# A change to a kernel

A Trainium2 kernel in raw Bass. Each change is traced through the code before it is run; then its result is given, and at the end why.

## The inputs

From the reference program:

~~~python
kernel_name = 'mk_prb_d1_jaxref_r8_5e9536'
~~~

The reference program's inputs, by name, type and shape:

~~~text
L0_attn_x: float32 [8, 512, 256]
L0_attn_W_cq: float32 [256, 128]
L0_attn_q_scale: float32 [128]
L0_attn_W_dq_nope: float32 [128, 2048]
L0_attn_W_dq_rope: float32 [128, 1024]
L0_attn_W_ckv: float32 [256, 64]
L0_attn_kv_scale: float32 [64]
L0_attn_W_dk_nope: float32 [64, 2048]
L0_attn_W_dv: float32 [64, 2048]
L0_attn_W_krope: float32 [256, 64]
L0_attn_W_o: float32 [2048, 256]
L0_ffn_gate_w: float32 [256, 32]
L0_ffn_wg: float32 [32, 256, 96]
L0_ffn_wu: float32 [32, 256, 96]
L0_ffn_wd: float32 [32, 96, 256]
L0_ffn_sg: float32 [256, 192]
L0_ffn_su: float32 [256, 192]
L0_ffn_sd: float32 [192, 256]
~~~

## The kernel

This version passes the check below. Parts that the changes do not touch are left out, as marked.

~~~python
from contextlib import ExitStack
import concourse.bass as bass
from concourse import mybir
F32 = mybir.dt.float32
F32R = mybir.dt.float32r
BF16 = mybir.dt.bfloat16
I32 = mybir.dt.int32
U8 = mybir.dt.uint8
ALU = mybir.AluOpType
ACT = mybir.ActivationFunctionType
AX = mybir.AxisListType
P = 128
B, S, H = 8, 512, 256
TT = S // P
KC = H // P
NH, NOPE, ROPE, VD = 16, 128, 64, 128
# ... lines 17 to 23 left out
HB = B // 2
# ... lines 25 to 37 left out
PT_AT = [0, 512, 1024, 896]
PT_W = 1280
# ... lines 40 to 45 stand in the diff
    if dve is not None:
        dve.wait_ge(hi_sem, hi_value)
        dve.tensor_tensor(lo, src, hi.bitcast(F32), ALU.subtract).then_inc(lo_sem, 1)
def product3(pe, out, lhs, rhs, first, last, **kw):
    (lh, ll), (rh, rl) = lhs, rhs
    pe.matmul(out, lh, rh, start=first, stop=False, **kw)
    pe.matmul(out, lh, rl, start=False, stop=False, **kw)
    return pe.matmul(out, ll, rh, start=False, stop=last, **kw)
def build(nc, x, wc, wqr, nopeT, dkT, dvT, wo, qscale, kvscale, rope, route_row, tile_no, wgu, wd, sgu, sd, out):
    with ExitStack() as top:
        def sem(name):
            return top.enter_context(nc.semaphore(name))
        def dram(name, shape, dt=F32):
            return nc.dram_tensor(name, shape, dt, kind="Internal").ap()
        xn_dram = dram("xn_dram", (NT, P, H))
# ... lines 61 to 67 stand in the diff
        sorted_y = dram("sorted_y", (NTILE * P, H))
        tile_expert = dram("tile_expert", (2, GSORT), U8)
        def sb(name, shape, dt=F32):
            return top.enter_context(nc.sbuf_tensor(name, shape, dt))
# ... lines 72 to 77 left out
        mask = sb("mask_add", [P, S])
        done = HeadsDone(sem)
        owner_stored = sem("owner_stored")
        ps = top.enter_context(nc.psum_tensor("ps", [P, 8, 512], F32))
        with ExitStack() as ctx:
            attention(nc, ctx, sem, x, wc, wqr, nopeT, dkT, dvT, wo, qscale, kvscale, rope, route_row, tile_no, sgu, sd,
                      xn_dram, base_dram, nqt_dram, nkv_dram, kt_dram, wq_dram, wvo_dram, sorted_x, tile_expert,
                      comb, slot_of, slot_top, slot_no, ident, owner, owner_stored, mask, done, ps)
        with ExitStack() as ctx:
            last = LastHeads(nc, ctx, sem)
            experts(nc, sem, last, rope, nqt_dram, kt_dram, nkv_dram, wq_dram, wvo_dram, done,
                    wgu, wd, sorted_x, sorted_y, tile_expert, base_dram,
                    comb, slot_of, slot_top, slot_no, ident, owner_stored, ps, out)
            heads_last(nc, ctx, sem, last, mask, nqt_dram, nkv_dram, base_dram, sorted_y,
                       slot_no, ident, done, ps, out)
def attention(nc, ctx, sem, x, wc, wqr, nopeT, dkT, dvT, wo, qscale, kvscale, rope, route_row, tile_no, sgu, sd,
              xn_dram, base_dram, nqt_dram, nkv_dram, kt_dram, wq_dram, wvo_dram, sorted_x, tile_expert,
              comb, slot_of, slot_top, slot_no, ident, owner, owner_stored, mask, done, ps):
    def sb(name, shape, dt=F32):
# ... lines 97 to 103 stand in the diff
    nkv = [sb(f"f_nkv{i}", [P, TT, KVR]) for i in range(2)]
    x_res = sb("f_x_res", [P, TT, H])
# ... lines 106 to 118 left out
    earlier = latents(nc.sbuf_tensor("earlier", [P, P], BF16))
# ... lines 120 to 122 left out
    loaded = sem("weights_loaded")
# ... lines 124 to 131 left out
    with ExitStack() as pctx:
# ... lines 133 to 143 left out
        with nc.Block() as block:
            @block.sync
            def _(sp):
# ... lines 147 to 152 left out
                for dst, src in ((wc_sb, wc), (rope_sb, rope), (sgu_sb, sgu), (sd_sb, sd)):
                    sp.dma_start(dst[:], src).then_inc(loaded, 16)
                sp.dma_start(kvs_bc[:], kvscale.rearrange("(a r) -> a r", a=1).to_broadcast([P, KVR]))\
                  .then_inc(loaded, 16)
                sp.dma_start(route_c[:], route_row.to_broadcast([P, NSTEP + NE * NE])).then_inc(loaded, 16)
                sp.dma_start(tile_c[:], tile_no).then_inc(loaded, 16)
# ... lines 159 to 164 left out
                sp.wait_ge(loaded, 7 * 16)
            @block.gpsimd
            def _(pool):
# ... lines 168 to 181 left out
            def _(pe):
# ... lines 183 to 193 left out
            def _(act):
# ... lines 195 to 199 left out
            def _(dve):
# ... lines 201 to 210 left out
    with lctx:
        project(nc, lctx, sem, x_t, x_in, x_loaded, XBUF, wc_sb, sgu_sb, sd_sb, kvs_bc, kt_s, rope_sb, minus_half, ident, comb, ps,
                xn_dram, base_dram, nqt_dram, nkv_dram, kt_dram, tile_expert, zeros, zero_part, zeros_stored, EARLY,
                route_c, tile_c, earlier, every, slot_of, slot_top, slot_no, owner, owner_stored, nqt, nkv, x_res, done)
    heads_first(nc, ctx, sem, nqt, nkv, x_res, wq_s, wvo_s, kt_s, rope_sb, ident, mask, ps,
                nqt_dram, nkv_dram, wq_dram, wvo_dram, base_dram, xn_dram, sorted_x, slot_no, zeros, done)
def project(nc, ctx, sem, x_t, x_in, x_loaded, XBUF, wc_sb, sgu_sb, sd_sb, kvs_bc, kt_s, rope_sb, minus_half, ident, comb, ps,
            xn_dram, base_dram, nqt_dram, nkv_dram, kt_dram, tile_expert, zeros, zero_part, zeros_stored, EARLY,
            route_c, tile_c, earlier, every, slot_of, slot_top, slot_no, owner, owner_stored, f_nqt, f_nkv, x_res, done):
    def sb(name, shape, dt=F32):
        return ctx.enter_context(nc.sbuf_tensor(name, shape, dt))
# ... lines 222 to 227 left out
    xnt = [sb(f"xnt{i}", [P, KC, S]) for i in range(2)]
# ... lines 229 to 240 left out
    kb = sb("kb", [P, TT, ROPE])
# ... lines 242 to 247 stand in the diff
    top8 = sb("top8", [P, TT, 8])
# ... lines 249 to 263 left out
    turn_ps = ps[:, 0, :]
    at_ps = [ps[0:k, 1, first:first + P] for first, k in CHUNKS]
# ... lines 266 to 272 stand in the diff
    gu_ready, silu_done, act_ready = sem("sh_gu_ready"), sem("sh_silu"), sem("sh_act_ready")
# ... lines 274 to 280 left out
    kt_stored, owner_turned, owner_ready = sem("kt_stored"), sem("owner_turned"), sem("owner_ready")
# ... lines 282 to 294 left out
    with nc.Block() as block:
        @block.sync
        def _(sp):
# ... lines 298 to 305 left out
            def store_latents(i):
# ... lines 307 to 313 stand in the diff
                    store_latents(i - 1)
# ... lines 315 to 325 left out
            for i in range(B):
# ... lines 327 to 333 stand in the diff
                sp.dma_start(f_nkv[i][:], nkv_dram[0]).then_inc(done.nkv_loaded[i], 16)
            sp.dma_start(x_res[:], base_t[0]).then_inc(done.xres_loaded, 16)
# ... lines 336 to 343 left out
        def _(pool):
# ... lines 345 to 357 left out
        def _(pe):
# ... lines 359 to 451 left out
        def _(act):
            def tokens_copy(i, kc):
                act.wait_ge(xt_ready, KC * i + kc + 1)
                act.activation(xnt[i % 2][:, kc, :], turn_ps, ACT.Copy).then_inc(xt_copied, 1)
            def first():
                for kc in range(KC):
                    tokens_copy(0, kc)
# ... lines 459 to 465 stand in the diff
                for k, (first, w) in enumerate(((0, QR), (CKV, KVR))):
# ... lines 467 to 471 left out
            def turned(i, t):
                act.wait_ge(at_ready, TT * i + t + 1)
                for c, (_, k) in enumerate(CHUNKS):
                    ins = act.activation(at[0:k, c, :], at_ps[c], ACT.Copy)
                ins.then_inc(at_copied, 1)
            def body(i, j):
# ... lines 478 to 498 left out
                act.activation(nqt[:, 0, :], turn_ps, ACT.Copy).then_inc(nk_hi, 1)
                act.wait_ge(kp_ready, i + 1)
                act.wait_ge(nkv_stored, 16 * i + 16)
                act.activation(nkv[:], kp[:, :, 0:KVR], ACT.Copy).then_inc(nkv_ready, 1)
# ... lines 503 to 506 left out
        def _(dve):
# ... lines 508 to 521 left out
            def layer_norm_apply(i):
# ... lines 523 to 526 left out
                for t in range(TT):
                    dve.tensor_scalar(xn[:, t, :], x_in[i % XBUF][:, t, :], mv[i % 2][:, t, 0:1], rstd[:, t:t + 1],
                                      ALU.subtract, ALU.mult).then_inc(xn_ready, 1)
# ... lines 530 to 541 left out
            def latents(i):
# ... lines 543 to 552 left out
                dve.wait_ge(kp_parts, i + 1)
                dve.tensor_tensor(kp[:, :, KVR:P], ka[:], kb[:], ALU.add)
# ... lines 555 to 561 stand in the diff
                ins.then_inc(gate_chain, 1)
                dve.wait_ge(gate_chain, 1 + GATE_CHAIN * i + step)
# ... lines 564 to 666 left out
class HeadsDone:
    def __init__(self, sem):
        self.nqt_loaded = [sem(f"nqt_loaded{i}") for i in range(2)]
        self.nkv_loaded = [sem(f"nkv_loaded{i}") for i in range(2)]
# ... lines 671 to 676 stand in the diff
        self.lat_hi, self.lat_lo = sem("lat_hi"), sem("lat_lo")
        self.acc_ready, self.res_added, self.res_stored = sem("acc_ready"), sem("res_added"), sem("res_stored")
def heads_first(nc, ctx, sem, nqt, nkv, x_res, wq_s, wvo_s, kt_s, rope_sb, ident, mask, ps,
                nqt_dram, nkv_dram, wq_dram, wvo_dram, base_dram, xn_dram, sorted_x, slot_no, zeros, done):
    def sb(name, shape, dt=F32):
        return ctx.enter_context(nc.sbuf_tensor(name, shape, dt))
# ... lines 683 to 689 left out
    carrier = sb("f_carrier", [P, ROWS])
# ... lines 691 to 697 stand in the diff
    spread = sb("f_spread", [P, 2, TT, 2, KVR])
    one = sb("f_one", [P, 1])
    prob = sb("f_prob", [P, 2, TT, S])
    pt = sb("f_pt", [P, 2, PT_ALL])
    lat = sb("f_lat", [P, 2, S])
    lat_s = [sb("f_lat_hi", [P, NP_, S], F32R), sb("f_lat_lo", [P, NP_, S], F32R)]
    q_ps = ps[:, 0:2, :].rearrange("p b (t h c) -> p (b t) h c", t=2, h=2)
    qt_ps = [ps[:, 0, :], ps[:, 1, :]]
# ... lines 706 to 708 left out
    norms = pt[:, :, PT_W:PT_ALL]
# ... lines 710 to 716 stand in the diff
    lat_hi, lat_lo = done.lat_hi, done.lat_lo
    acc_ready, res_added, res_stored = done.acc_ready, done.res_added, done.res_stored
# ... lines 719 to 727 left out
    class Batches:
        def __init__(self, now, last, following):
            self.now, self.last, self.following = now, last, following
        def back(self, g, lag):
            if 0 <= g - lag < NH:
                return self.now, g - lag
            return None if g >= NH + lag or self.last is None else (self.last, g - lag + NH)
# ... lines 735 to 738 left out
        def piece(self, g):
            p, par = divmod(g, 2)
            if par == 0 and p in (QUART - 2, QUART - 1) and self.last is not None:
                return self.last, 1, p - QUART + 2
            if par == 0 and p in (NP_ - 2, NP_ - 1):
                return self.now, 0, p - NP_ + 2
            return None
# ... lines 746 to 759 left out
    with nc.Block() as block:
        @block.sync
        def _(sp):
# ... lines 763 to 765 left out
            def during(b):
                sp.wait_ge(q_ready, NP_ * b + QUART)
                sp.dma_start(nqt[0][:].bitcast(F32), nqt_dram[b + 1]).then_inc(nqt_loaded[0], 16)
# ... lines 769 to 771 left out
                sp.dma_start(nqt[1][:].bitcast(F32), nqt_dram[b + 1]).then_inc(nqt_loaded[1], 16)
# ... lines 773 to 795 left out
        def _(pool):
# ... lines 797 to 806 left out
            def latent_lo(b, q):
                pool.wait_ge(lat_hi, NP_ * b + q + 1)
                pool.tensor_tensor(lat_s[1][:, q, :], lat[:, q % 2, :], lat_s[0][:, q, :].bitcast(F32),
                                   ALU.subtract).then_inc(lat_lo, 1)
# ... lines 811 to 831 left out
        def _(pe):
# ... lines 833 to 838 stand in the diff
                    if t == 2 and after_piece is not None:
                        pe.wait_ge(res_added, after_piece)
                    mm = product3(pe, q_ps[:, t], [nqt[p // QUART][:, i, t * P:(t + 1) * P] for i in range(2)],
# ... lines 842 to 844 left out
            def queries_turn(b, p):
                pe.wait_ge(q_abs, NP_ * b + p + 1)
                pe.wait_ge(q_done, NP_ * b + p + 1)
                for i in range(2):
                    for t in range(TT):
                        mm = pe.transpose(qt_ps[i][:, t * P:(t + 1) * P], qp[:, t, i, :], ident[:])
                    mm.then_inc(qt_ready, 1)
            def scores(b, g, k):
                qt = Q_ORDER[k]
                if k == 0:
                    pe.wait_ge(qt_lo, NH * b + g + 1)
                if not (isinstance(b, int) and unit(b, g, k) < 2):
# ... lines 857 to 864 stand in the diff
                    if not (isinstance(b, int) and b == 0 and g == 0):
# ... lines 866 to 876 left out
                if now is not None:
                    b, g = now
                    for qt in range(TT):
                        pe.wait_ge(exp_done, unit(b, g, Q_ORDER.index(qt)) + 1)
                        for kt in range(qt + 1):
                            at = PT_AT[kt] + (qt - kt) * P
                            mm = pe.transpose(pt_ps[:, at:at + P], prob[:, g % 2, qt, kt * P:(kt + 1) * P], ident[:])
                if now is not None or before is not None:
                    mm.then_inc(pt_ready, 1)
            def values(b, p):
# ... lines 887 to 893 left out
                for kt in range(TT):
                    w = S - kt * P
                    for par in range(2):
                        mm = pe.matmul(o_ps[par * KVR:(par + 1) * KVR, kt * P:S], nkv[half][:, kt, :],
                                       pt[:, par, PT_AT[kt]:PT_AT[kt] + w], start=kt == 0, stop=kt == TT - 1,
                                       skip_group_check=True)
                mm.then_inc(pv_ready, 1)
            def piece(b, rnd, tp, bank_free):
                bank_free()
                pe.wait_ge(lat_lo, NP_ * b + QUART * (rnd + 1))
                for t in range(2):
                    for q in range(QUART * rnd, QUART * (rnd + 1)):
                        rows = slice((2 * tp + t) * P, (2 * tp + t + 1) * P)
                        mm = product3(pe, acc_ps[:, t, :], [a[:, q, rows] for a in lat_s],
                                      [w[:, q, :] for w in wvo_s], t == 0 and q % QUART == 0,
                                      t == 1 and q % QUART == QUART - 1, skip_group_check=True)
                mm.then_inc(acc_ready, 1)
            def step(bt, g):
# ... lines 912 to 918 stand in the diff
                    queries(*bt.next_pair(p), 4 * todo[0] + 2 * todo[1] + todo[2] + 1 if todo else None)
# ... lines 920 to 934 left out
            for tp in range(2):
                piece(HB - 1, 1, tp, lambda: pe.wait_ge(res_added, 4 * (HB - 1) + 2 + tp))
        @block.scalar
        def _(act):
            def queries_latent(b, p):
                act.wait_ge(q_ready, NP_ * b + p + 1)
# ... lines 941 to 947 stand in the diff
                i = g % 2
                act.wait_ge(max_ready, unit(b, g, k) + 1)
                act.activation(prob[:, i, qt, 0:w], prob[:, i, qt, 0:w], ACT.Exp, bias=negmax[:, i, qt:qt + 1],
                               scale=-1.0, accum_out=rowsum[:, g // 2 % 2, i, qt:qt + 1]).then_inc(exp_done, 1)
            def turned(now, before):
# ... lines 953 to 956 left out
                lo, hi = 512 if now is not None else PT_W, PT_W if before is None else PT_ALL
                if before is not None and not (isinstance(b, int) and NH * b + g < 4):
                    act.wait_ge(lat_normed, NP_ * b + g // 2 - 1)
                act.activation(pt[:, g % 2, lo:hi], pt_ps[:, lo:hi], ACT.Copy).then_inc(pt_act, 1)
            def latent_hi(b, q):
                act.wait_ge(lat_normed, NP_ * b + q + 1)
                act.activation(lat_s[0][:, q, :], lat[:, q % 2, :], ACT.Copy).then_inc(lat_hi, 1)
            def step(bt, g):
                p, par = divmod(g, 2)
                nxt = bt.next_pair(p)
                if g < NH and par == 0:
                    t = TILES * bt.now + p
                    if t >= ROWS:
                        act.wait_ge(scattered[t % ROWS], 16 * TOPK * (t // ROWS))
                    act.dma_start(xn_row[t % ROWS][:], xn_dram[t]).then_inc(row_loaded[t % ROWS], 16)
# ... lines 972 to 977 stand in the diff
                    queries_latent(*nxt)
# ... lines 979 to 985 left out
                turned(bt.back(g, 1), bt.back(g, 3))
                if g < NH:
                    exps(bt.now, g, 3)
# ... lines 989 to 994 stand in the diff
            def queries_rope(b, p):
# ... lines 996 to 1002 left out
                dve.wait_ge(q_rope, NP_ * b + p + 1)
                dve.tensor_tensor(qp[:, :, :, KVR:P], qa[:], qb[:], ALU.add).then_inc(q_done, 1)
# ... lines 1005 to 1011 stand in the diff
                w = (qt + 1) * P
                dve.wait_ge(s_ready, unit(b, g, k) + 1)
                at = TT * (g % 2) + k
                dve.memset(carry[:, at:at + 1], 0.0)
                dve.tensor_tensor_reduce(prob[:, i, qt, 0:w], s_ps[k % 2][:, 0:w], mask[:, S - w:S], -1.0, -MASKED,
                                         ALU.add, ALU.min, negmax[:, i, qt:qt + 1]).then_inc(max_ready, 1)
# ... lines 1018 to 1040 left out
            def step(bt, g):
                p, par = divmod(g, 2)
                nxt = bt.next_pair(p)
# ... lines 1044 to 1060 left out
                if nxt and par == 0:
                    queries_rope(*nxt)
# ... lines 1063 to 1073 left out
def heads_last(nc, ctx, sem, last, mask, nqt_dram, nkv_dram, base_dram, sorted_y,
               slot_no, ident, done, ps, out):
    def sb(name, shape, dt=F32):
        return ctx.enter_context(nc.sbuf_tensor(name, shape, dt))
# ... lines 1078 to 1082 left out
    wq_s, wvo_s, rope_sb, kt, nqt, nkv, share = last.wq, last.wvo, last.rope, last.kt, last.nqt, last.nkv, last.share
# ... lines 1084 to 1086 left out
    carrier = sb("l_carrier", [P, 2])
# ... lines 1088 to 1094 stand in the diff
    spread = sb("l_spread", [P, 2, TT, 2, KVR])
    one = sb("l_one", [P, 1])
    prob = sb("l_prob", [P, 2, TT, S])
    pt = sb("l_pt", [P, 2, PT_ALL])
    lat = sb("l_lat", [P, 2, S])
    lat_s = [sb("l_lat_hi", [P, NP_, S], F32R), sb("l_lat_lo", [P, NP_, S], F32R)]
    q_ps = ps[:, 0:2, :].rearrange("p b (t h c) -> p (b t) h c", t=2, h=2)
    qt_ps = [ps[:, 0, :], ps[:, 1, :]]
    s_ps = [ps[:, 2, :], ps[:, 3, :]]
    pt_ps = ps[:, 4:7, :].rearrange("p b n -> p (b n)")
    o_ps = ps[:, 7, :]
    norms = pt[:, :, PT_W:PT_ALL]
# ... lines 1107 to 1113 stand in the diff
    lat_hi, lat_lo = done.lat_hi, done.lat_lo
    acc_ready, res_added, res_stored = done.acc_ready, done.res_added, done.res_stored
# ... lines 1116 to 1126 left out
    class Batches:
        def __init__(self, now, last, following):
            self.now, self.last, self.following = now, last, following
        def back(self, g, lag):
            if 0 <= g - lag < NH:
                return self.now, g - lag
            return None if g >= NH + lag or self.last is None else (self.last, g - lag + NH)
# ... lines 1134 to 1140 left out
        def to_merge(self, g):
            if g == QUART - 1 and self.last is not None:
                return self.last
            return self.now if g == NH + QUART - 1 else None
        def piece(self, g):
            p, par = divmod(g, 2)
            if par == 0 and p in (QUART - 2, QUART - 1) and self.last is not None:
                return self.last, 1, p - QUART + 2
            if par == 0 and p in (NP_ - 2, NP_ - 1):
                return self.now, 0, p - NP_ + 2
            return None
# ... lines 1152 to 1167 left out
    with nc.Block() as block:
        @block.sync
        def _(sp):
# ... lines 1171 to 1176 left out
            def during(b):
                sp.wait_ge(q_ready, NP_ * b + QUART)
                sp.dma_start(nqt[0][:].bitcast(F32), nqt_dram[b + 1]).then_inc(nqt_loaded[0], 16)
# ... lines 1180 to 1182 left out
                sp.dma_start(nqt[1][:].bitcast(F32), nqt_dram[b + 1]).then_inc(nqt_loaded[1], 16)
# ... lines 1184 to 1194 left out
        def _(pool):
# ... lines 1196 to 1202 left out
            def latent_lo(b, q):
                pool.wait_ge(lat_hi, NP_ * b + q + 1)
                pool.tensor_tensor(lat_s[1][:, q, :], lat[:, q % 2, :], lat_s[0][:, q, :].bitcast(F32),
                                   ALU.subtract).then_inc(lat_lo, 1)
# ... lines 1207 to 1226 left out
        def _(pe):
# ... lines 1228 to 1233 stand in the diff
                    pe.wait_ge(last.loaded, 16 * last.LOADS)
                for t in range(TT):
                    if t == 2 and after_piece is not None:
                        pe.wait_ge(res_added, after_piece)
                    mm = product3(pe, q_ps[:, t], [nqt[p // QUART][:, i, t * P:(t + 1) * P] for i in range(2)],
# ... lines 1239 to 1241 left out
            def queries_turn(b, p):
                pe.wait_ge(q_abs, NP_ * b + p + 1)
                pe.wait_ge(q_done, NP_ * b + p + 1)
                for i in range(2):
                    for t in range(TT):
                        mm = pe.transpose(qt_ps[i][:, t * P:(t + 1) * P], qp[:, t, i, :], ident[:])
                    mm.then_inc(qt_ready, 1)
            def scores(b, g, k):
                qt = Q_ORDER[k]
                if k == 0:
                    pe.wait_ge(qt_lo, NH * b + g + 1)
                if not (isinstance(b, int) and unit(b, g, k) < 2):
# ... lines 1254 to 1261 stand in the diff
                    if not (b == HB and g == 0):
# ... lines 1263 to 1273 left out
                if now is not None:
                    b, g = now
                    for qt in range(TT):
                        pe.wait_ge(exp_done, unit(b, g, Q_ORDER.index(qt)) + 1)
                        for kt in range(qt + 1):
                            at = PT_AT[kt] + (qt - kt) * P
                            mm = pe.transpose(pt_ps[:, at:at + P], prob[:, g % 2, qt, kt * P:(kt + 1) * P], ident[:])
                if now is not None or before is not None:
                    mm.then_inc(pt_ready, 1)
            def values(b, p):
# ... lines 1284 to 1290 left out
                for kt in range(TT):
                    w = S - kt * P
                    for par in range(2):
                        mm = pe.matmul(o_ps[par * KVR:(par + 1) * KVR, kt * P:S], nkv[half][:, kt, :],
                                       pt[:, par, PT_AT[kt]:PT_AT[kt] + w], start=kt == 0, stop=kt == TT - 1,
                                       skip_group_check=True)
                mm.then_inc(pv_ready, 1)
            def piece(b, rnd, tp, bank_free):
                bank_free()
                pe.wait_ge(lat_lo, NP_ * b + QUART * (rnd + 1))
                for t in range(2):
                    for q in range(QUART * rnd, QUART * (rnd + 1)):
                        rows = slice((2 * tp + t) * P, (2 * tp + t + 1) * P)
                        mm = product3(pe, acc_ps[:, t, :], [a[:, q, rows] for a in lat_s],
                                      [w[:, q, :] for w in wvo_s], t == 0 and q % QUART == 0,
                                      t == 1 and q % QUART == QUART - 1, skip_group_check=True)
                mm.then_inc(acc_ready, 1)
            def step(bt, g):
# ... lines 1309 to 1315 stand in the diff
                    queries(*bt.next_pair(p), 4 * todo[0] + 2 * todo[1] + todo[2] + 1 if todo else None)
# ... lines 1317 to 1331 left out
            for tp in range(2):
                piece(B - 1, 1, tp, lambda: pe.wait_ge(res_added, 4 * (B - 1) + 2 + tp))
        @block.scalar
        def _(act):
# ... lines 1336 to 1343 left out
            def queries_latent(b, p):
                act.wait_ge(q_ready, NP_ * b + p + 1)
# ... lines 1346 to 1352 stand in the diff
                i = g % 2
                act.wait_ge(max_ready, unit(b, g, k) + 1)
                act.activation(prob[:, i, qt, 0:w], prob[:, i, qt, 0:w], ACT.Exp, bias=negmax[:, i, qt:qt + 1],
                               scale=-1.0, accum_out=rowsum[:, g // 2 % 2, i, qt:qt + 1]).then_inc(exp_done, 1)
            def turned(now, before):
# ... lines 1358 to 1361 left out
                lo, hi = 512 if now is not None else PT_W, PT_W if before is None else PT_ALL
                if before is not None and not (isinstance(b, int) and NH * b + g < 4):
                    act.wait_ge(lat_normed, NP_ * b + g // 2 - 1)
                act.activation(pt[:, g % 2, lo:hi], pt_ps[:, lo:hi], ACT.Copy).then_inc(pt_act, 1)
            def latent_hi(b, q):
                act.wait_ge(lat_normed, NP_ * b + q + 1)
                act.activation(lat_s[0][:, q, :], lat[:, q % 2, :], ACT.Copy).then_inc(lat_hi, 1)
            def step(bt, g):
                p, par = divmod(g, 2)
                nxt = bt.next_pair(p)
# ... lines 1372 to 1374 left out
                c = bt.gathered_tile(g, 2 * PACE + 1)
                if c is not None:
                    keep_total(c, c % 2)
# ... lines 1378 to 1383 stand in the diff
                    queries_latent(*nxt)
# ... lines 1385 to 1391 left out
                turned(bt.back(g, 1), bt.back(g, 3))
                if g < NH:
                    exps(bt.now, g, 3)
# ... lines 1395 to 1400 stand in the diff
            def queries_rope(b, p):
# ... lines 1402 to 1410 left out
            def add_row(c, par, n, k):
# ... lines 1412 to 1417 left out
                dve.scalar_tensor_tensor(total[par][:], rows[par][:, k, :], share[:, c, k:k + 1],
                                         (base if k == 0 else total)[par][:], ALU.mult, ALU.add).then_inc(totalled, 1)
# ... lines 1420 to 1426 stand in the diff
                w = (qt + 1) * P
                dve.wait_ge(s_ready, unit(b, g, k) + 1)
                at = TT * (g % 2) + k
                dve.memset(carry[:, at:at + 1], 0.0)
                dve.tensor_tensor_reduce(prob[:, i, qt, 0:w], s_ps[k % 2][:, 0:w], mask[:, S - w:S], -1.0, -MASKED,
                                         ALU.add, ALU.min, negmax[:, i, qt:qt + 1]).then_inc(max_ready, 1)
# ... lines 1433 to 1466 left out
            def step(bt, g):
                p, par = divmod(g, 2)
                nxt = bt.next_pair(p)
# ... lines 1470 to 1483 left out
                if nxt and par == 1:
                    queries_lo(*nxt, 0)
                    queries_lo(*nxt, 1)
# ... lines 1487 to 1493 left out
                if nxt and par == 0:
                    queries_rope(*nxt)
# ... lines 1496 to 1501 left out
            dve.wait_ge(last.loaded, 16 * last.LOADS)
# ... lines 1503 to 1508 left out
class LastHeads:
    def __init__(self, nc, ctx, sem):
        def sb(name, shape, dt=F32):
            return ctx.enter_context(nc.sbuf_tensor(name, shape, dt))
        self.wq = [sb("l_wq_hi_h", [P, NH, P], F32R), sb("l_wq_lo_h", [P, NH, P], F32R)]
# ... lines 1514 to 1525 stand in the diff
        for k in range(2):
# ... lines 1527 to 1533 stand in the diff
    def find_shares(self, dve, c, comb, slot_of, slot_top):
        t = GATHERED[c]
# ... lines 1536 to 1538 left out
def experts(nc, sem, last, rope, nqt_dram, kt_dram, nkv_dram, wq_dram, wvo_dram, done,
            wgu, wd, sorted_x, sorted_y, tile_expert, base_dram,
            comb, slot_of, slot_top, slot_no, ident, owner_stored, ps, out):
    with ExitStack() as ctx:
        combine = Combine(nc, ctx, sem, base_dram, sorted_y[0:GSORT * P], comb, slot_of, slot_top, slot_no, out)
        sorted_tiles(nc, ctx, sem, last, rope, nqt_dram, kt_dram, nkv_dram, wq_dram, wvo_dram, done, comb, slot_of, slot_top,
                     combine, wgu, wd, sorted_x, sorted_y, tile_expert, owner_stored, ident, ps)
class Combine:
    def __init__(self, nc, ctx, sem, base_dram, sorted_y, comb, slot_of, slot_top, slot_no, out):
        def sb(name, shape, dt=F32):
            return ctx.enter_context(nc.sbuf_tensor(f"{name}_b", shape, dt))
# ... lines 1550 to 1566 left out
    def load_base(self, sp, m, par=0):
        sp.wait_ge(self.s["summed"], TOPK * m + (TOPK + 1 - TOPK * self.nbuf))
        sp.dma_start(self.base[par][:], self.base_dram[m]).then_inc(self.base_loaded[par], 16)
    def store(self, sp, m, par=0):
# ... lines 1571 to 1596 left out
    def add(self, dve, m, k, before=None, par=0):
        before = m if before is None else before
# ... lines 1599 to 1605 left out
        last = (self.base if k == 0 else self.sum)[par]
        dve.wait_ge(self.s["summed"], TOPK * m + TOPK + k)
        dve.scalar_tensor_tensor(self.sum[par][:], self.rows[par][u][:, place, :], self.share[:, k:k + 1],
                                 last[:], ALU.mult, ALU.add).then_inc(self.s["summed"], 1)
        if place == 0 and not (isinstance(m, int) and m + self.nbuf >= NT):
            self.copy_indices(dve, m + self.nbuf, u, par)
def sorted_tiles(nc, ctx, sem, last, rope, nqt_dram, kt_dram, nkv_dram, wq_dram, wvo_dram, done, comb, slot_of, slot_top,
                 combine, wgu, wd, sorted_x, sorted_y, tile_expert, owner_stored, ident, ps):
    def sb(name, shape, dt=F32):
        return ctx.enter_context(nc.sbuf_tensor(name, shape, dt))
# ... lines 1616 to 1660 left out
    with nc.Block() as block:
        @block.sync
        def _(sp):
# ... lines 1664 to 1699 left out
        def _(pool):
# ... lines 1701 to 1708 left out
        def _(pe):
            pe.wait_ge(expert_loaded, 16)
            words = expert_row[:].bitcast(I32)
            def steps(i, js):
                read = {}
# ... lines 1714 to 1761 left out
        def _(act):
# ... lines 1763 to 1785 left out
        def _(dve):
# ... lines 1787 to 1860 left out
~~~

## The check

Each version is built for the chip and then run in the instruction-level simulator with its race detector on. The run must end, and the outputs must be finite and agree with the reference within bounds. A version can fail by a data race, a semaphore race, a deadlock, NaN or inf, wrong values, a read of memory that it has not written, or a refusal by the build. The simulator fills memory that was never written with NaN and refuses most reads of bytes that still belong to an earlier tile.

## Change 1, to the kernel above

~~~diff
--- before.py
+++ after.py
@@ -40,6 +40,7 @@
 NORM_W = 2 * P
 PT_ALL = PT_W + NORM_W
 Q_ORDER = [3, 2, 1, 0]
+SMALL = S // 2
 def split(dve, act, hi, lo, src, hi_sem, hi_value, lo_sem, hi_inc=1):
     if act is not None:
         act.activation(hi, src, ACT.Copy).then_inc(hi_sem, hi_inc)
@@ -61,7 +62,7 @@
         base_dram = dram("base_dram", (NT, P, H))
         nqt_dram = dram("nqt_dram", (B, P, 2, S))
         nkv_dram = dram("nkv_dram", (B, P, TT, KVR))
-        kt_dram = dram("kt_dram", (B - HB, P, 2, S))
+        kt_dram = dram("kt_dram", (B - HB, P, 2, S)), dram("ktf_dram", (B - HB, P, SMALL))
         wq_dram = dram("wq_dram", (2, P, NH, P))
         wvo_dram = dram("wvo_dram", (2, P, NP_, H))
         sorted_x = dram("sorted_x", (NTILE * P, H))
@@ -97,7 +98,7 @@
         return ctx.enter_context(nc.sbuf_tensor(name, shape, dt))
     wq_s = [sb("wq_hi", [P, NH, P], F32R), sb("wq_lo", [P, NH, P], F32R)]
     wvo_s = [sb("wvo_hi", [P, NP_, H], F32R), sb("wvo_lo", [P, NP_, H], F32R)]
-    kt_s = [sb("kt_hi", [P, HB, S], F32R), sb("kt_lo", [P, HB, S], F32R)]
+    kt_s = [sb("kt_hi", [P, HB, S], F32R), sb("kt_lo", [P, HB, S], F32R), sb("kt_f", [P, HB, SMALL])]
     rope_sb = sb("rope_sb", [P, 2, TT, 2, ROPE])
     minus_half = sb("minus_half", [P, 2 * TT])
     nqt = [sb(f"f_nqt{i}", [P, 2, S], F32R) for i in range(2)]
@@ -242,6 +243,7 @@
     nkv = sb("nkv_out", [P, TT, KVR])
     nqt = sb("nqt_out", [P, 2, S], F32R)
     kt_out = sb("kt_out", [P, 2, S], F32R)
+    ktf_out = sb("ktf_out", [P, SMALL])
     expg = sb("expg", [P, TT, NE])
     gate = sb("gate", [P, TT, NE])
     score = sb("score", [P, TT, NE + 2])
@@ -266,7 +268,7 @@
     gu_ps, out_ps = ps[:, 6, 0:2 * FSH], ps[:, 7, 0:H]
     owner_ps = ps[0:2, 3, 0:P]
     def keys(i):
-        return (kt_s[0][:, i, :], kt_s[1][:, i, :]) if i < HB else (kt_out[:, 0, :], kt_out[:, 1, :])
+        return [k[:, i, :] for k in kt_s] if i < HB else (kt_out[:, 0, :], kt_out[:, 1, :], ktf_out[:])
     var_ready, rstd_ready, xn_ready = sem("var_ready"), sem("rstd_ready"), sem("xn_ready")
     norm_chain, gate_chain = sem("norm_chain"), sem("gate_chain")
     xt_ready, xt_copied = sem("xt_ready"), sem("xt_copied")
@@ -307,7 +309,8 @@
                 sp.wait_ge(nk_lo, 2 * i + 2)
                 sp.dma_start(nqt_dram[i], nqt[:].bitcast(F32)).then_inc(nq_stored, 16)
                 if i >= HB:
-                    sp.dma_start(kt_dram[i - HB], kt_out[:].bitcast(F32)).then_inc(kt_stored, 16)
+                    sp.dma_start(kt_dram[0][i - HB], kt_out[:].bitcast(F32)).then_inc(kt_stored, 16)
+                    sp.dma_start(kt_dram[1][i - HB], ktf_out[:]).then_inc(kt_stored, 16)
             def body(i, j):
                 if i > 0:
                     store_base(i - 1)
@@ -327,7 +330,7 @@
                 body(i, i + 1 if i + 1 < B else None)
             store_base(B - 1)
             store_latents(B - 1)
-            sp.wait_ge(kt_stored, 16 * (B - HB))
+            sp.wait_ge(kt_stored, 32 * (B - HB))
             for i in range(2):
                 sp.dma_start(f_nqt[i][:].bitcast(F32), nqt_dram[0]).then_inc(done.nqt_loaded[i], 16)
             for i in range(2):
@@ -459,7 +462,8 @@
             def keys_hi(i):
                 act.wait_ge(nk_ready, 2 * i + 2)
                 if i > HB:
-                    act.wait_ge(kt_stored, 16 * (i - HB))
+                    act.wait_ge(kt_stored, 32 * (i - HB))
+                act.activation(keys(i)[2], turn_ps[:, 0:SMALL], ACT.Copy)
                 act.activation(keys(i)[0], turn_ps, ACT.Copy).then_inc(nk_hi, 1)
             def squares(i, t):
                 act.wait_ge(c_ready, TT * i + t + 1)
@@ -555,7 +559,7 @@
                 dve.tensor_tensor(kp[:, :, 0:KVR], tkv[:], kvs_bc[:].unsqueeze(1).to_broadcast([P, TT, KVR]),
                                   ALU.mult).then_inc(kp_ready, 1)
             def latents_lo(i, k):
-                hi, lo = (nqt[:, 0, :], nqt[:, 1, :]) if k == 0 else keys(i)
+                hi, lo = (nqt[:, 0, :], nqt[:, 1, :]) if k == 0 else keys(i)[0:2]
                 dve.wait_ge(nk_hi, 2 * i + k + 1)
                 dve.tensor_tensor(lo, turn_ps, hi.bitcast(F32), ALU.subtract).then_inc(nk_lo, 1)
             def gate_chained(i, step, ins):
@@ -671,6 +675,7 @@
         self.xres_loaded = sem("xres_loaded")
         self.q_ready, self.q_abs, self.q_rope, self.q_done = sem("q_ready"), sem("q_abs"), sem("q_rope"), sem("q_done")
         self.qt_ready, self.qt_hi, self.qt_lo = sem("qt_ready"), sem("qt_hi"), sem("qt_lo")
+        self.qt_copied = sem("qt_copied")
         self.s_ready, self.max_ready, self.exp_done = sem("s_ready"), sem("max_ready"), sem("exp_done")
         self.rinv_ready, self.spread_ready = sem("rinv_ready"), sem("spread_ready")
         self.pt_dve, self.pv_ready, self.lat_normed = sem("pt_dve"), sem("pv_ready"), sem("lat_normed")
@@ -691,7 +696,8 @@
     qp = sb("f_qp", [P, TT, 2, P])
     qa = sb("f_qa", [P, TT, 2, ROPE])
     qb = sb("f_qb", [P, TT, 2, ROPE])
-    qt_s = [[[sb(f"f_qt{i}{j}_{k}", [P, S], F32R) for k in ("hi", "lo")] for j in range(2)] for i in range(2)]
+    qt_s = [[[sb(f"f_qt{i}{j}_{k}", [P, SMALL], F32R) for k in ("hi", "lo")] for j in range(2)] for i in range(2)]
+    qt_f = [[sb(f"f_qt{i}{j}", [P, SMALL]) for j in range(2)] for i in range(2)]
     negmax = sb("f_negmax", [P, 2, TT])
     rowsum = sb("f_rowsum", [P, 2, 2, TT])
     rinv = sb("f_rinv", [P, 2, 2, TT])
@@ -710,7 +716,7 @@
     acc_ps = ps[:, 1, :].rearrange("p (t n) -> p t n", t=2)
     nqt_loaded, nkv_loaded, xres_loaded = done.nqt_loaded, done.nkv_loaded, done.xres_loaded
     q_ready, q_abs, q_rope, q_done = done.q_ready, done.q_abs, done.q_rope, done.q_done
-    qt_ready, qt_hi, qt_lo = done.qt_ready, done.qt_hi, done.qt_lo
+    qt_ready, qt_hi, qt_lo, qt_copied = done.qt_ready, done.qt_hi, done.qt_lo, done.qt_copied
     s_ready, max_ready, exp_done = done.s_ready, done.max_ready, done.exp_done
     rinv_ready, spread_ready = done.rinv_ready, done.spread_ready
     pt_dve, pv_ready, lat_normed = done.pt_dve, done.pv_ready, done.lat_normed
@@ -833,6 +839,7 @@
             def queries(b, p, after_piece=None):
                 if not (isinstance(b, int) and b == 0 and p == 0):
                     pe.wait_ge(qt_lo, NH * b + 2 * p)
+                    pe.wait_ge(qt_copied, NH * b + 2 * p)
                 if p % QUART == 0:
                     pe.wait_ge(nqt_loaded[p // QUART], 16 * b + 16)
                 for t in range(TT):
@@ -857,8 +864,14 @@
                     pe.wait_ge(max_ready, unit(b, g, k) - 1)
                 w = (qt + 1) * P
                 s = s_ps[k % 2]
-                product3(pe, s[:, 0:w], [a[:, qt * P:w] for a in qt_s[g // 2 % 2][g % 2]],
-                         [a[:, b, 0:w] for a in kt_s], True, True).then_inc(s_ready, 1)
+                if w > SMALL:
+                    mm = product3(pe, s[:, 0:w], [a[:, qt * P - SMALL:w - SMALL] for a in qt_s[g // 2 % 2][g % 2]],
+                                  [a[:, b, 0:w] for a in kt_s[0:2]], True, True)
+                else:
+                    pe.wait_ge(qt_copied, NH * b + g + 1)
+                    mm = pe.matmul(s[:, 0:w], qt_f[g // 2 % 2][g % 2][:, qt * P:w],
+                                   kt_s[2][:, b, 0:w], start=True, stop=True)
+                mm.then_inc(s_ready, 1)
             def turn(now, before):
                 if now is not None:
                     b, g = now
@@ -912,7 +925,10 @@
                 p, par = divmod(g, 2)
                 todo = bt.piece(g)
                 if todo:
-                    piece(*todo, lambda: pe.wait_ge(qt_lo, NH * bt.now + 2 * p + 2))
+                    def read():
+                        pe.wait_ge(qt_lo, NH * bt.now + 2 * p + 2)
+                        pe.wait_ge(qt_copied, NH * bt.now + 2 * p + 2)
+                    piece(*todo, read)
                 if g < NH:
                     scores(bt.now, g, 0)
                 if par == 0 and bt.next_pair(p):
@@ -941,7 +957,10 @@
                 act.activation(qp[:, :, :, 0:KVR], q_ps[:, :, :, 0:KVR], ACT.Copy).then_inc(q_abs, 1)
             def queries_hi(b, p, i):
                 act.wait_ge(qt_ready, NH * b + 2 * p + i + 1)
-                act.activation(qt_s[p % 2][i][0][:], qt_ps[i], ACT.Copy).then_inc(qt_hi, 1)
+                act.activation(qt_s[p % 2][i][0][:], qt_ps[i][:, SMALL:S], ACT.Copy).then_inc(qt_hi, 1)
+            def queries_copy(b, p, i):
+                act.wait_ge(qt_ready, NH * b + 2 * p + i + 1)
+                act.activation(qt_f[p % 2][i][:], qt_ps[i][:, 0:SMALL], ACT.Copy).then_inc(qt_copied, 1)
             def exps(b, g, k):
                 qt = Q_ORDER[k]
                 w = (qt + 1) * P
@@ -972,6 +991,8 @@
                 if nxt and par == 1:
                     queries_hi(*nxt, 0)
                     queries_hi(*nxt, 1)
+                    queries_copy(*nxt, 0)
+                    queries_copy(*nxt, 1)
                 if g < NH:
                     exps(bt.now, g, 0)
                 if nxt and par == 0:
@@ -989,6 +1010,8 @@
             queries_latent(0, 0)
             queries_hi(0, 0, 0)
             queries_hi(0, 0, 1)
+            queries_copy(0, 0, 0)
+            queries_copy(0, 0, 1)
             pipeline(step)(act)
         @block.vector
         def _(dve):
@@ -1005,7 +1028,7 @@
             def queries_lo(b, p, i):
                 dve.wait_ge(qt_hi, NH * b + 2 * p + i + 1)
                 hi, lo = qt_s[p % 2][i]
-                dve.tensor_tensor(lo[:], qt_ps[i], hi[:].bitcast(F32), ALU.subtract).then_inc(qt_lo, 1)
+                dve.tensor_tensor(lo[:], qt_ps[i][:, SMALL:S], hi[:].bitcast(F32), ALU.subtract).then_inc(qt_lo, 1)
             def maxima(b, g, k):
                 qt = Q_ORDER[k]
                 i = g % 2
@@ -1088,7 +1111,8 @@
     qp = sb("l_qp", [P, TT, 2, P])
     qa = sb("l_qa", [P, TT, 2, ROPE])
     qb = sb("l_qb", [P, TT, 2, ROPE])
-    qt_s = [[[sb(f"l_qt{i}{j}_{k}", [P, S], F32R) for k in ("hi", "lo")] for j in range(2)] for i in range(2)]
+    qt_s = [[[sb(f"l_qt{i}{j}_{k}", [P, SMALL], F32R) for k in ("hi", "lo")] for j in range(2)] for i in range(2)]
+    qt_f = [[sb(f"l_qt{i}{j}", [P, SMALL]) for j in range(2)] for i in range(2)]
     negmax = sb("l_negmax", [P, 2, TT])
     rowsum = sb("l_rowsum", [P, 2, 2, TT])
     rinv = sb("l_rinv", [P, 2, 2, TT])
@@ -1107,7 +1131,7 @@
     acc_ps = ps[:, 1, :].rearrange("p (t n) -> p t n", t=2)
     nqt_loaded, nkv_loaded, xres_loaded = done.nqt_loaded, done.nkv_loaded, done.xres_loaded
     q_ready, q_abs, q_rope, q_done = done.q_ready, done.q_abs, done.q_rope, done.q_done
-    qt_ready, qt_hi, qt_lo = done.qt_ready, done.qt_hi, done.qt_lo
+    qt_ready, qt_hi, qt_lo, qt_copied = done.qt_ready, done.qt_hi, done.qt_lo, done.qt_copied
     s_ready, max_ready, exp_done = done.s_ready, done.max_ready, done.exp_done
     rinv_ready, spread_ready = done.rinv_ready, done.spread_ready
     pt_dve, pv_ready, lat_normed = done.pt_dve, done.pv_ready, done.lat_normed
@@ -1228,6 +1252,7 @@
             def queries(b, p, after_piece=None):
                 if not (isinstance(b, int) and b == 0 and p == 0):
                     pe.wait_ge(qt_lo, NH * b + 2 * p)
+                    pe.wait_ge(qt_copied, NH * b + 2 * p)
                 if p % QUART == 0:
                     pe.wait_ge(nqt_loaded[p // QUART], 16 * b + 16)
                 if b == HB and p == 0:
@@ -1254,8 +1279,14 @@
                     pe.wait_ge(max_ready, unit(b, g, k) - 1)
                 w = (qt + 1) * P
                 s = s_ps[k % 2]
-                product3(pe, s[:, 0:w], [a[:, qt * P:w] for a in qt_s[g // 2 % 2][g % 2]],
-                         [kt[b - HB][:, i, 0:w] for i in range(2)], True, True).then_inc(s_ready, 1)
+                if w > SMALL:
+                    mm = product3(pe, s[:, 0:w], [a[:, qt * P - SMALL:w - SMALL] for a in qt_s[g // 2 % 2][g % 2]],
+                                  [kt[b - HB][:, i, 0:w] for i in range(2)], True, True)
+                else:
+                    pe.wait_ge(qt_copied, NH * b + g + 1)
+                    mm = pe.matmul(s[:, 0:w], qt_f[g // 2 % 2][g % 2][:, qt * P:w],
+                                   last.kt_f[b - HB][:, 0:w], start=True, stop=True)
+                mm.then_inc(s_ready, 1)
             def turn(now, before):
                 if now is not None:
                     b, g = now
@@ -1309,7 +1340,10 @@
                 p, par = divmod(g, 2)
                 todo = bt.piece(g)
                 if todo:
-                    piece(*todo, lambda: pe.wait_ge(qt_lo, NH * bt.now + 2 * p + 2))
+                    def read():
+                        pe.wait_ge(qt_lo, NH * bt.now + 2 * p + 2)
+                        pe.wait_ge(qt_copied, NH * bt.now + 2 * p + 2)
+                    piece(*todo, read)
                 if g < NH:
                     scores(bt.now, g, 0)
                 if par == 0 and bt.next_pair(p):
@@ -1346,7 +1380,10 @@
                 act.activation(qp[:, :, :, 0:KVR], q_ps[:, :, :, 0:KVR], ACT.Copy).then_inc(q_abs, 1)
             def queries_hi(b, p, i):
                 act.wait_ge(qt_ready, NH * b + 2 * p + i + 1)
-                act.activation(qt_s[p % 2][i][0][:], qt_ps[i], ACT.Copy).then_inc(qt_hi, 1)
+                act.activation(qt_s[p % 2][i][0][:], qt_ps[i][:, SMALL:S], ACT.Copy).then_inc(qt_hi, 1)
+            def queries_copy(b, p, i):
+                act.wait_ge(qt_ready, NH * b + 2 * p + i + 1)
+                act.activation(qt_f[p % 2][i][:], qt_ps[i][:, 0:SMALL], ACT.Copy).then_inc(qt_copied, 1)
             def exps(b, g, k):
                 qt = Q_ORDER[k]
                 w = (qt + 1) * P
@@ -1378,6 +1415,8 @@
                 if nxt and par == 1:
                     queries_hi(*nxt, 0)
                     queries_hi(*nxt, 1)
+                    queries_copy(*nxt, 0)
+                    queries_copy(*nxt, 1)
                 if g < NH:
                     exps(bt.now, g, 0)
                 if nxt and par == 0:
@@ -1395,6 +1434,8 @@
             queries_latent(HB, 0)
             queries_hi(HB, 0, 0)
             queries_hi(HB, 0, 1)
+            queries_copy(HB, 0, 0)
+            queries_copy(HB, 0, 1)
             pipeline(step)(act)
         @block.vector
         def _(dve):
@@ -1420,7 +1461,7 @@
             def queries_lo(b, p, i):
                 dve.wait_ge(qt_hi, NH * b + 2 * p + i + 1)
                 hi, lo = qt_s[p % 2][i]
-                dve.tensor_tensor(lo[:], qt_ps[i], hi[:].bitcast(F32), ALU.subtract).then_inc(qt_lo, 1)
+                dve.tensor_tensor(lo[:], qt_ps[i][:, SMALL:S], hi[:].bitcast(F32), ALU.subtract).then_inc(qt_lo, 1)
             def maxima(b, g, k):
                 qt = Q_ORDER[k]
                 i = g % 2
@@ -1514,12 +1555,13 @@
         self.wvo = [sb("l_wvo_hi_h", [P, NP_, H], F32R), sb("l_wvo_lo_h", [P, NP_, H], F32R)]
         self.rope = sb("l_rope_h", [P, TT, 2, ROPE])
         self.kt = [sb(f"l_kt{i}", [P, 2, S], F32R) for i in range(B - HB)]
+        self.kt_f = [sb(f"l_ktf{i}", [P, SMALL]) for i in range(B - HB)]
         self.nqt = [sb(f"l_nqt{i}", [P, 2, S], F32R) for i in range(2)]
         self.nkv = [sb(f"l_nkv{i}", [P, TT, KVR]) for i in range(2)]
         self.share = sb("l_share", [P, len(GATHERED), TOPK])
         self.found = sb("l_found", [P, TOPK, NE])
         self.loaded = sem("l_weights_loaded")
-        self.LOADS = 2 + 2 + 1 + B - HB
+        self.LOADS = 2 + 2 + 1 + 2 * (B - HB)
     def load(self, sp, rope, nqt_dram, kt_dram, nkv_dram, wq_dram, wvo_dram, done):
         for k in range(2):
             sp.dma_start(self.wq[k][:].bitcast(F32), wq_dram[k]).then_inc(self.loaded, 16)
@@ -1527,7 +1569,8 @@
             sp.dma_start(self.wvo[k][:].bitcast(F32), wvo_dram[k]).then_inc(self.loaded, 16)
         sp.dma_start(self.rope[:], rope[:, 0]).then_inc(self.loaded, 16)
         for b in range(B - HB):
-            sp.dma_start(self.kt[b][:].bitcast(F32), kt_dram[b]).then_inc(self.loaded, 16)
+            sp.dma_start(self.kt[b][:].bitcast(F32), kt_dram[0][b]).then_inc(self.loaded, 16)
+            sp.dma_start(self.kt_f[b][:], kt_dram[1][b]).then_inc(self.loaded, 16)
         for i in range(2):
             sp.dma_start(self.nqt[i][:].bitcast(F32), nqt_dram[HB]).then_inc(done.nqt_loaded[i], 16)
             sp.dma_start(self.nkv[i][:], nkv_dram[HB]).then_inc(done.nkv_loaded[i], 16)
~~~

### Trace

1. Hunks in order.
- `SMALL = S // 2` = 256.
- `kt_dram` becomes a pair; the second part `ktf_dram` is (4, P, 256).
- `kt_s` gains `kt_f` [P, 4, 256] F32; `project` gains `ktf_out` [P, 256].
- `keys(i)` returns three views.
- `store_latents` issues two DMAs on `kt_stored`; its waits go from 16 to 32 per batch.
- `keys_hi` adds an ACT copy of `turn_ps[:, 0:SMALL]` (bank 0). `latents_lo` slices `keys(i)[0:2]`.
- New semaphore `qt_copied`.
- Both head phases: `qt_s` shrinks to 256 columns and `qt_f` is added; PE `queries`, `scores` and `piece` get `qt_copied` waits; ACT gets `queries_copy`; `queries_hi` and `queries_lo` use columns 256:512.
- `LastHeads`: `kt_f` tiles, `LOADS`, extra loads.

2. `kt_stored`. For i = 4, SP waits `nk_lo` >= 10 and issues two DMAs, total 32. `keys_hi(5)` waits 32*(5-4) = 32. The stores of batch 5 need `nk_lo` >= 12, which follows `keys_hi(5)`, so they cannot supply part of that 32. Batch 7 waits 96; SP ends on 32*4 = 128. Each wait is the full sum of everything that can have been issued, so early completions of a later DMA cannot fill it.

3. Is the `ktf_out` write ordered before its store? The copy to `keys(i)[2]` has no increment; the next ACT instruction does `.then_inc(nk_hi, 1)`. The Trainium skill's PSUM page calls the ScalarE queue strict FIFO, and updates attached to an engine instruction fire at completion. The chain is ACT f copy, ACT hi copy, `nk_hi`, DVE `latents_lo`, `nk_lo`, SP. `turned` in `project` also increments only on its last copy, and PE consumes all of them. The rewrite of `ktf_out` stands after the `kt_stored` wait. DVE reads bank 0 only after `nk_hi`, so here the two bank-0 readers are also serial.

4. Unpacking. `latents_lo` takes two of three views. `product3` unpacks pairs: it receives two `qt_s` tiles and `kt_s[0:2]`, or two `kt` halves. `kt_dram[0][i - HB]` and `kt_dram[1][i - HB]` match the tuple. Printed readers of the changed names are updated.

5. Score slices, `Q_ORDER = [3, 2, 1, 0]`. qt = 3: w = 512, lhs 384-256 = 128 to 256, rhs 0:512. qt = 2: w = 384, lhs 0 to 128. qt = 1: w = 256, not above SMALL, `qt_f` 128:256, keys 0:256. qt = 0: `qt_f` 0:128, keys 0:128. Every slice is within 256 columns and names the right tokens, since hi/lo hold columns 256:512 and `qt_f` holds 0:256. Operands of the new matmul are both F32 in SBUF, output at most 256 fp32 in one bank, as `values` does with F32 `nkv` and `pt`. A single matmul with start and stop replaces a three-part sum; precision does not drop.

6. Is `qt_f` written before it is read? Prologue: `queries_copy(0, 0, 0)` and `(0, 0, 1)` bring `qt_copied` to 2. Head g = 0 waits 1, g = 1 waits 2. Pair 1 is copied in ACT step 1, giving 4; g = 2 waits 3. Middle: b = 1, g = 6 waits 23, satisfied by pair 3 of that batch, whose copies reach 24. Second phase starts at 64 counts; HB's prologue makes 66 and g = 0 waits 65. The last head waits 16*7+16 = 128, which all pairs supply.

7. Is `qt_f` overwritten too early? Pair p+1 writes slot (p+1)%2, last read by pair p-1. The copy waits `qt_ready` of pair p+1, raised by PE transposes issued during pair p's steps, after pair p-1's scores. The TensorE page says matmuls complete in program order, so the reads are over.

8. Are banks 0 and 1 overwritten under the copy? `queries(b, p)` waits `qt_copied` >= NH*b + 2p: for b = 0, p = 1 it is 2, both prologue copies. `piece` writes bank 1; `read` waits NH*now + 2p + 2, for p = 3 that is 8, pairs 0 to 3 all copied. Later tp pieces after the last head follow with all pairs already copied. PE writes are closed against the new ACT reads.

9. Could the added waits deadlock? `queries_copy` waits the same `qt_ready` values that `queries_hi(1)` has already met, so ACT blocks on nothing new. PE's new waits need only those copies, issued in step 2p-1 before its `exps`. No cycle appears.

10. Bank sharing of readers. ACT order is hi(0), hi(1), copy(0), copy(1). DVE `queries_lo(0)` needs only `qt_hi` for i = 0, and reads bank 0 columns 256:512. ACT `queries_copy(0)` reads bank 0 columns 0:256. Neither waits for the other; the same holds in bank 1. The Trainium skill's PSUM page says two engines on one bank and quadrant collide on silicon, read against read included. So this is a real hazard on the chip. Both accesses are reads, of disjoint bytes, and no data dependence is broken. Whether the race detector reports two reads in one bank is not shown. In the passing code PE waits both `q_abs` and `q_done`, which hints that ACT's and DVE's reads of `q_ps` were independent; lines 996 to 1002, which would decide it, are left out.

11. `LastHeads`: loads are 2 + 2 + 1 + 8 = 13 and `LOADS` = 5 + 2*4 = 13. PE waits 16*13 before the first use at b = HB. `kt_f` is loaded from `ktf_dram`, whose stores SP waited for at 128.

12. Space. Per partition, `qt_s` falls from 16 KiB to 8 KiB and `qt_f` adds 4 KiB. First heads: `kt_f` adds 4 KiB, net 0. `project`: 4 + 1 KiB more. Experts phase: 4 KiB more from `LastHeads`; last heads net 0. Totals cannot be formed from the printed lines.

13. Weighing. Counts, slices, lifetimes and operands close. The riskiest new access is the ACT copy of `qt_ps` columns 0:256 beside DVE `queries_lo` in the same bank. Against PE it is closed by `pe.wait_ge(qt_copied, NH * b + 2 * p)`; against DVE it is two reads with no line ordering them. If the detector counts that as a bank conflict, B comes first; SBUF space is a smaller risk. The forecast is a pass, with that reservation.

Verdict before the run: it passes the check (chance of passing: 66 in 100).

### Result

The version failed with a data race.

~~~text
PsumBankConflict: PSUM bank conflict (core 0): Activation READ(ps) and the earlier DVE READ(ps) both use PSUM bank 0, partitions 0-31, and nothing orders them: the earlier instruction is DVE instruction #493 and engine Activation is only synchronized with DVE instructions through #492.
Prior Instruction I-7793 : DVE TensorTensor wait:S[qt_hi]>=1 out=[dt.float32r@f_qt00_lo_set:[[256, 128], [1, 256]]] in=[dt.float32@ps_set+256:[[4096, 128], [1, 256]], dt.float32@f_qt00_hi_set:[[256, 128], [1, 256]]] op=AluOpType.subtract  update:S[qt_lo]++1
Current Instruction I-6640 : ACT Activation wait:S[qt_ready]>=1 out=[dt.float32@f_qt00_set:[[256, 128], [1, 256]]] in=[dt.float32@ps_set:[[4096, 128], [1, 256]], 0, 1, 0] func=ActivationFunctionType.Copy  update:S[qt_copied]++1
~~~

## Trying a fix

Step 10 found it: I-7793 is `queries_lo(0, 0, 0)`, DVE #493, reading bank 0; I-6640 is `queries_copy(0, 0, 0)`, with DVE known through #492. Copying before each `queries_hi` makes its `qt_hi` order the reads. Both prologues and both steps need this, without another wait.

~~~diff
--- before.py
+++ after.py
@@ -990,8 +990,8 @@
                     act.dma_start(xn_row[t % ROWS][:], xn_dram[t]).then_inc(row_loaded[t % ROWS], 16)
                 if nxt and par == 1:
+                    queries_copy(*nxt, 0)
                     queries_hi(*nxt, 0)
+                    queries_copy(*nxt, 1)
                     queries_hi(*nxt, 1)
-                    queries_copy(*nxt, 0)
-                    queries_copy(*nxt, 1)
                 if g < NH:
                     exps(bt.now, g, 0)
@@ -1009,8 +1009,8 @@
                     exps(bt.now, g, 3)
             queries_latent(0, 0)
+            queries_copy(0, 0, 0)
             queries_hi(0, 0, 0)
+            queries_copy(0, 0, 1)
             queries_hi(0, 0, 1)
-            queries_copy(0, 0, 0)
-            queries_copy(0, 0, 1)
             pipeline(step)(act)
         @block.vector
@@ -1414,8 +1414,8 @@
                     keep_total(c, c % 2)
                 if nxt and par == 1:
+                    queries_copy(*nxt, 0)
                     queries_hi(*nxt, 0)
+                    queries_copy(*nxt, 1)
                     queries_hi(*nxt, 1)
-                    queries_copy(*nxt, 0)
-                    queries_copy(*nxt, 1)
                 if g < NH:
                     exps(bt.now, g, 0)
@@ -1433,8 +1433,8 @@
                     exps(bt.now, g, 3)
             queries_latent(HB, 0)
+            queries_copy(HB, 0, 0)
             queries_hi(HB, 0, 0)
+            queries_copy(HB, 0, 1)
             queries_hi(HB, 0, 1)
-            queries_copy(HB, 0, 0)
-            queries_copy(HB, 0, 1)
             pipeline(step)(act)
         @block.vector
~~~

Each copy now precedes the `queries_hi` whose `qt_hi` releases `queries_lo` on that bank, so the DVE read comes after both ACT reads. Earlier `queries_lo` reads are closed by PE's `qt_lo` wait before it rewrites the bank. No count, tile or wait changes, and the copies wait only for `qt_ready`, so no cycle is added. The remaining risk is a second fault that the early stop hid, in the later phase or in the left-out lines. Chance of passing: 88 in 100.

The patched version passed the check.

The pass confirms that ACT's copy ahead of each `queries_hi` orders the two reads; it was not run on a chip, and no run tested the hunks alone. The patch cures the fault without another wait and keeps the change whole. It gives up the overlap of a copy with `queries_lo` in the same bank, and `queries_lo(1)` now also comes after `queries_copy(0)`, which reads the other bank; `queries_copy(1)` may still run beside `queries_lo(0)`. A `qt_copied` wait in `queries_lo` is another place to mend.

## Why change 1 failed

The rule is in the message and on the Trainium skill's PSUM page: two engines on one bank and quadrant conflict, reads included, even at disjoint columns. Before the change ACT's only read of this bank at this point was the hi copy, and `dve.wait_ge(qt_hi, ...)` put DVE behind it.

A chip would be harmed if the reads overlapped: the page measured ScalarE-read with VectorE-read raising `PSUM_COLLISION`, with mostly wrong data.

The trace in hindsight. Step 10 found the exact pair and that neither waits for the other. It then left open whether the race detector reports two reads, and step 13 turned that into a pass. The PSUM page's "reads against reads included", together with the missing wait, was reason enough to forecast a failure. The hint drawn from `q_abs` and `q_done` proves nothing: PE waiting for both engines says nothing of how they are ordered with each other.

Step 8 closed the banks against PE writes only, which is right as far as it goes. Step 9's point that ACT "blocks on nothing new" is true and stays true in the patched version, where each copy waits for the same `qt_ready` count as the `queries_hi` behind it.

Step 3 rightly saw that in `keys_hi` the extra copy stands before the instruction that raises `nk_hi`, which keeps DVE behind both reads. The patched version gives the head phases that same order.

To carry over. When a change adds a ScalarE read of a PSUM bank and quadrant that VectorE also reads, look for a chain of waits and queue order that orders the two reads; the same holds if either access is a write. Disjoint columns and the absence of a write do not excuse the pair, and an increment raised before the added read does not cover it.
